# A change to a kernel

A Trainium2 kernel in raw Bass. Each change is traced through the code before it is run; then its result is given, and at the end why.

## The inputs

From the reference program:

~~~python
kernel_name = 'mk_conv_seq_d2_conv_nhwc512_r4_353f43'
~~~

The reference program's inputs, by name, type and shape:

~~~text
x: float32 [8, 16, 16, 128]
L0_conv_gn_scale: float32 [128]
L0_conv_gn_bias: float32 [128]
L0_conv_wq: float32 [128, 128]
L0_conv_bq: float32 [128]
L0_conv_wk: float32 [128, 128]
L0_conv_bk: float32 [128]
L0_conv_wv: float32 [128, 128]
L0_conv_bv: float32 [128]
L0_conv_wo: float32 [128, 128]
L0_conv_bo: float32 [128]
L1_conv_w_qkv: float32 [128, 384]
L1_conv_b_qkv: float32 [384]
L1_conv_w_out: float32 [128, 128]
L1_conv_b_out: float32 [128]
L1_conv_gamma: float32 [1, 1, 1, 128]
L1_conv_beta: float32 [1, 1, 1, 128]
~~~

## The kernel

This version passes the check below.

~~~python
from contextlib import ExitStack
import concourse.bass as bass
from concourse import mybir
F32 = mybir.dt.float32
F32R = mybir.dt.float32r
ALU = mybir.AluOpType
ACT = mybir.ActivationFunctionType
AX_X = mybir.AxisListType.X
GROUPS = 32
HEADS = 8
EPS = 1e-05
def build(nc, x, gn_scale, gn_bias, wq, bq, wk, bk, wv, bv, wo, bo, w_qkv, b_qkv, w_out, b_out, gamma, beta, out):
    B, H, W, C = x.shape
    L = H * W
    P = 128
    J = L // P
    HD = C // HEADS
    GC = C // GROUPS
    SCALE = float(C) ** -0.5
    X_LOADS = [(0, 2), (2, 4), (4, 6), (6, 8)]
    STAT_SETS = [(0, 2), (2, 8)]
    assert C == P and J == 2 and B == 8
    x_d = x.rearrange("b h w c -> b (h w) c").rearrange("b (p j) c -> b p (j c)", j=J)
    y_d = out.rearrange("b h w c -> b (h w) c").rearrange("b (p j) c -> b p (j c)", j=J)
    with ExitStack() as ctx:
        def sb(name, shape, dt=F32):
            return ctx.enter_context(nc.sbuf_tensor(name, shape, dt))
        def ps(name, shape):
            return ctx.enter_context(nc.psum_tensor(name, shape, F32))
        def sem(name):
            return ctx.enter_context(nc.semaphore(name))
        ident = sb("ident", [P, P])
        group_neg = sb("group_neg", [P, P])
        head_mask = sb("head_mask", [P, P])
        wq_s, wk_s, wv_s, wo_s = (sb(n, [P, C]) for n in ("wq_s", "wk_s", "wv_s", "wo_s"))
        w1 = sb("w1", [P, 3, C])
        w1_hi = sb("w1_hi", [P, 3, C], F32R)
        w1_lo = sb("w1_lo", [P, 3, C], F32R)
        wout_s = sb("wout_s", [P, C])
        wout_sig = sb("wout_sig", [P, C])
        VECS = 11
        GNS, GNB, BQ, BV, BO, BQ1, BK1, BV1, BOUT, GAMMA, BETA = range(VECS)
        EARLY = BQ + 1
        vec_rows = sb("vec_rows", [VECS, C])
        turned = sb("turned", [P, 3 * C])
        wqT, wkT, wvT = (turned[:, n * C:(n + 1) * C] for n in range(3))
        vec = sb("vec", [P, VECS])
        ones = sb("ones", [P, P])
        bo_diag, bq1_diag, sig_diag, yb_diag = (sb(n, [P, C]) for n in ("bo_diag", "bq1_diag", "sig_diag", "yb_diag"))
        bq1_b = sb("bq1_b", [P, C])
        a_hi = sb("a_hi", [P, C], F32R)
        a_lo = sb("a_lo", [P, C], F32R)
        a_bias = sb("a_bias", [P, 1])
        wvo = sb("wvo", [P, C])
        bvb = sb("bvb", [P, C])
        bv1b = sb("bv1b", [P, C])
        val_bias = sb("val_bias", [P, C])
        y_bias = sb("y_bias", [P, C])
        sig_e, sig_d, sig, yb_t, yb_u = (sb(n, [P, 1]) for n in ("sig_e", "sig_d", "sig", "yb_t", "yb_u"))
        neg_half = sb("neg_half", [P, B])
        table_load = sb("table_load", [P, 1])
        def row(v, a=1):
            return v.rearrange("(a c) -> a c", a=a)
        LATE_VECTORS = [(BV, row(bv)), (BO, row(bo)), (BQ1, row(b_qkv, 3)), (BOUT, row(b_out)),
                        (GAMMA, gamma.rearrange("a b c d -> (a b c) d")), (BETA, beta.rearrange("a b c d -> (a b c) d"))]
        x_all = sb("x_all", [P, B, J * C])
        xT_all = sb("xT_all", [P, B, L])
        x1b_all = sb("x1b_all", [P, B, J * C])
        y_all = sb("y_all", [P, B, J * C])
        stats = sb("stats", [P, B, 6])
        mv = sb("mv", [P, B, 2])
        dev = sb("dev", [P, B])
        dev2 = sb("dev2", [P, B])
        var_t = sb("var_t", [P, B])
        var_g = sb("var_g", [P, B])
        rstd = sb("rstd", [P, B])
        gn_a = sb("gn_a", [P, B])
        neg_mean = sb("neg_mean", [P, B])
        gn_ba = sb("gn_ba", [P, B])
        gn_b = sb("gn_b", [P, B])
        hT = sb("hT", [P, L])
        hT_hi = sb("hT_hi", [P, L], F32R)
        hT_lo = sb("hT_lo", [P, L], F32R)
        uT_hi = sb("uT_hi", [P, L], F32R)
        uT_lo = sb("uT_lo", [P, L], F32R)
        vals = sb("vals", [P, J, C + 1])
        neg_smax = sb("neg_smax", [P, J])
        probs = sb("probs", [P, J, L])
        probsT = sb("probsT", [P, J, L])
        inv_sum = sb("inv_sum", [P, J])
        x1 = sb("x1", [P, J * C])
        x1T_hi = sb("x1T_hi", [P, L], F32R)
        x1T_lo = sb("x1T_lo", [P, L], F32R)
        neg_kmax = sb("neg_kmax", [P, 1])
        kT_exp = sb("kT_exp", [P, L])
        k_sum = sb("k_sum", [P, 1])
        k_inv = sb("k_inv", [P, 1])
        k_exp = sb("k_exp", [P, J * C])
        v1 = sb("v1", [P, J, C])
        q_b = sb("q_b", [P, J, C])
        q_max = sb("q_max", [P, J * HEADS])
        q_sh = sb("q_sh", [P, J * C])
        q_exp = sb("q_exp", [P, J * C])
        q_sum = sb("q_sum", [P, J * HEADS])
        q_inv = sb("q_inv", [P, J * HEADS])
        q_sm = sb("q_sm", [P, J * C])
        qT = sb("qT", [P, L])
        ctxT = sb("ctxT", [P, C])
        m_s = sb("m_s", [P, C])
        b_u = ps("b_u", [P, 512])
        b_val = ps("b_val", [P, 512])
        b_s = ps("b_s", [P, 512])
        b_att = ps("b_att", [P, 512])
        b_k = ps("b_k", [P, 512])
        b_qv = ps("b_qv", [P, 512])
        b_q = ps("b_q", [P, 512])
        b_y = ps("b_y", [P, 512])
        u_ps = b_u[:, 0:L]
        val_ps = b_val[:, 0:J * C].rearrange("p (j c) -> p j c", j=J)
        s_ps = b_s[:, :].rearrange("p (j l) -> p j l", j=J)
        att_ps = b_att[:, 0:J * (C + 1)].rearrange("p (j c) -> p j c", j=J)
        x1T_ps, kT_ps, k_ps = b_k[:, 0:L], b_k[:, L:2 * L], b_k[:, 0:L]
        qv_ps = b_qv[:, :].rearrange("p (j a c) -> p j a c", j=J, a=2)
        qT_ps = b_q[:, 0:L]
        ctx_ps, m_ps, y_ps = b_y[:, 0:C], b_y[:, C:2 * C], b_y[:, 2 * C:2 * C + J * C]
        XT_BANKS = [b_y, b_q, b_qv, b_k]
        xT_ps = [b[:, 0:L] for b in XT_BANKS]
        wT_ps, vecT_ps, a_ps, fold_ps, rows_ps = b_s, b_att, b_u, b_val, b_q
        val_bias_ps = b_att[:, C:2 * C]
        stat_ps = [b_val, b_y]
        x_in = [sem(f"x_in{n}") for n in range(len(X_LOADS))]
        qk_in, vo_in, w1_in, wout_in, vec_in, gn_in = (
            sem(n) for n in ("qk_in", "vo_in", "w1_in", "wout_in", "vec_in", "gn_in"))
        ones_ready = sem("ones_ready")
        zero_set, pool_set, ident_ready, group_ready, heads_ready, pow_ready = (
            sem(n) for n in ("zero_set", "pool_set", "ident_ready", "group_ready", "heads_ready", "pow_ready"))
        xT_done, stats_done, xT_copied = sem("xT_done"), sem("stats_done"), sem("xT_copied")
        wT_done, wT_copied, vecT_done, vec_ready = sem("wT_done"), sem("wT_copied"), sem("vecT_done"), sem("vec_ready")
        dve_own, pool_own = sem("dve_own"), sem("pool_own")
        stat_free, mean_copied, vecT_free, sig_ready = (
            sem(n) for n in ("stat_free", "mean_copied", "vecT_free", "sig_ready"))
        gnT_done, scales_ready, w1_hi_ready, val_bias_done, val_bias_ready = (
            sem(n) for n in ("gnT_done", "scales_ready", "w1_hi_ready", "val_bias_done", "val_bias_ready"))
        mv_ready, mean_done, dev_ready, var_done, var_ready = (
            sem(n) for n in ("mv_ready", "mean_done", "dev_ready", "var_done", "var_ready"))
        a_done, a_hi_ready, a_lo_ready, diag_ready, fold_done, fold_ready, w1_split = (
            sem(n) for n in ("a_done", "a_hi_ready", "a_lo_ready", "diag_ready", "fold_done", "fold_ready", "w1_split"))
        sig_exp, sig_diag_ready, sig_rows, wout_ready, y_rows_done, rows_ready = (
            sem(n) for n in ("sig_exp", "sig_diag_ready", "sig_rows", "wout_ready", "y_rows_done", "rows_ready"))
        h_ready, h_hi_ready, h_lo_ready = sem("h_ready"), sem("h_hi_ready"), sem("h_lo_ready")
        u_done, u_hi_ready, u_lo_ready = sem("u_done"), sem("u_hi_ready"), sem("u_lo_ready")
        val_done, val_ready = sem("val_done"), sem("val_ready")
        s_done, smax_ready, probs_ready = sem("s_done"), sem("smax_ready"), sem("probs_ready")
        pT_done, pT_ready, att_done = sem("pT_done"), sem("pT_ready"), sem("att_done")
        inv_ready, x1_ready, x1b_ready = sem("inv_ready"), sem("x1_ready"), sem("x1b_ready")
        x1T_done, x1T_hi_ready, x1T_lo_ready = sem("x1T_done"), sem("x1T_hi_ready"), sem("x1T_lo_ready")
        kT_done, kmax_ready, kexp_ready = sem("kT_done"), sem("kmax_ready"), sem("kexp_ready")
        kinv_ready, k_done, k_ready = sem("kinv_ready"), sem("k_done"), sem("k_ready")
        qv_done, v_ready, qb_ready, qmax_ready = sem("qv_done"), sem("v_ready"), sem("qb_ready"), sem("qmax_ready")
        qsh_ready, qexp_ready, qsum_ready, qinv_ready, q_ready = (
            sem(n) for n in ("qsh_ready", "qexp_ready", "qsum_ready", "qinv_ready", "q_ready"))
        qT_done, qT_ready, ctx_done, ctx_ready = sem("qT_done"), sem("qT_ready"), sem("ctx_done"), sem("ctx_ready")
        m_done, m_ready, y_done, y_ready = sem("m_done"), sem("m_ready"), sem("y_done"), sem("y_ready")
        stored = sem("stored")
        def active(b):
            return not isinstance(b, int) or 0 <= b < B
        def ready(eng, signal, b):
            eng.wait_ge(signal, b + 1)
        def freed(eng, signal, b):
            if not isinstance(b, int) or b > 0:
                eng.wait_ge(signal, b)
        def at(b, n):
            return isinstance(b, int) and b == n
        DEPTH = 4
        def pipeline(eng, step):
            for i in range(DEPTH + 1):
                step(i)
            with eng.Fori(DEPTH + 1, B) as i:
                step(i)
            for i in range(B, B + DEPTH):
                step(i)
        own_count = {}
        def own(eng, signal, ins):
            own_count[signal.name] = own_count.get(signal.name, 0) + 1
            ins.then_inc(signal, 1)
            eng.wait_ge(signal, own_count[signal.name])
        block = ctx.enter_context(nc.Block())
        @block.sync
        def _(sp):
            def load_x(n):
                a, b = X_LOADS[n]
                sp.dma_start(x_all[:, a:b, :], x_d[a:b].rearrange("b p f -> p b f")).then_inc(x_in[n], 16)
            def load_vec(r, v, signal):
                sp.dma_start(vec_rows[r:r + v.shape[0], :], v).then_inc(signal, 16)
            load_x(0)
            sp.dma_start(wq_s[:, :], wq).then_inc(qk_in, 16)
            sp.dma_start(wk_s[:, :], wk).then_inc(qk_in, 16)
            load_x(1)
            for r, v in ((GNS, gn_scale), (GNB, gn_bias), (BQ, bq)):
                load_vec(r, row(v), gn_in)
            load_x(2)
            sp.dma_start(wv_s[:, :], wv).then_inc(vo_in, 16)
            sp.dma_start(wo_s[:, :], wo).then_inc(vo_in, 16)
            for r, v in LATE_VECTORS:
                load_vec(r, v, vec_in)
            load_x(3)
            sp.dma_start(w1[:, :, :], w_qkv.rearrange("k (a c) -> k a c", a=3)).then_inc(w1_in, 16)
            sp.dma_start(wout_s[:, :], w_out).then_inc(wout_in, 16)
            with sp.Fori(0, B) as b:
                ready(sp, y_ready, b)
                sp.dma_start(y_d[b], y_all[:, b, :]).then_inc(stored, 16)
            sp.wait_ge(stored, 16 * B)
        @block.gpsimd
        def _(pool):
            pool.memset(ident[:, :], 0.0).then_inc(zero_set, 1)
            pool.wait_ge(zero_set, 1)
            pool.affine_select(out=ident[:, :], in_=ident[:, :], compare_op=ALU.not_equal, fill=1.0, base=0,
                               pattern=[[-1, P]], channel_multiplier=1).then_inc(ident_ready, 1)
            pool.memset(neg_half[:, :], -0.5)
            pool.memset(group_neg[:, :], -1.0 / GC)
            pool.memset(head_mask[:, :], 1.0).then_inc(pool_set, 1)
            n = 1
            for square, side, signal in ((group_neg, GC, group_ready), (head_mask, HD, heads_ready)):
                v = square[:, :].rearrange("p (g s) -> p g s", s=side)
                pool.wait_ge(pool_set, n)
                pool.affine_select(out=v, in_=v, compare_op=ALU.is_ge, fill=0.0, base=0,
                                   pattern=[[-side, C // side], [0, side]],
                                   channel_multiplier=1).then_inc(pool_set, 1)
                n += 1
                pool.wait_ge(pool_set, n)
                pool.affine_select(out=v, in_=v, compare_op=ALU.is_ge, fill=0.0, base=side - 1,
                                   pattern=[[side, C // side], [0, side]],
                                   channel_multiplier=-1).then_inc(signal, 1)
            pool.memset(vals[:, :, C:C + 1], 1.0)
            pool.memset(ones[:, :], 1.0).then_inc(ones_ready, 1)
            def inv_std(n):
                a, b = STAT_SETS[n]
                pool.wait_ge(var_ready, n + 1)
                pool.tensor_tensor(rstd[:, a:b], var_g[:, a:b], neg_half[:, a:b], ALU.pow).then_inc(pow_ready, 1)
            def set_deviations_1():
                a, b = STAT_SETS[1]
                pool.wait_ge(mean_copied, 1)
                pool.wait_ge(mv_ready, b)
                own(pool, pool_own, pool.tensor_tensor(dev[:, a:b], mv[:, a:b, 0], neg_mean[:, a:b], ALU.add))
                own(pool, pool_own, pool.tensor_tensor(dev2[:, a:b], dev[:, a:b], dev[:, a:b], ALU.mult))
                pool.tensor_tensor(var_t[:, a:b], dev2[:, a:b], mv[:, a:b, 1], ALU.add).then_inc(dev_ready, 1)
            def set_scales_1():
                a, b = STAT_SETS[1]
                pool.wait_ge(pow_ready, 2)
                own(pool, pool_own, pool.tensor_tensor(gn_a[:, a:b], rstd[:, a:b],
                                                       vec[:, GNS:GNS + 1].to_broadcast([P, b - a]), ALU.mult))
                own(pool, pool_own, pool.tensor_tensor(gn_ba[:, a:b], neg_mean[:, a:b], gn_a[:, a:b], ALU.mult))
                pool.tensor_tensor(gn_b[:, a:b], gn_ba[:, a:b], vec[:, GNB:GNB + 1].to_broadcast([P, b - a]),
                                   ALU.add).then_inc(scales_ready, 1)
            def spread(out, v):
                return pool.tensor_copy(out[:, :], vec[:, v:v + 1].to_broadcast([P, C]))
            def diagonal(out, column):
                return pool.tensor_tensor(out[:, :], ident[:, :], column.to_broadcast([P, C]), ALU.mult)
            inv_std(0)
            pool.wait_ge(vec_ready, 1)
            diagonal(bo_diag, vec[:, BO:BO + 1])
            spread(bvb, BV).then_inc(diag_ready, 1)
            spread(bv1b, BV1)
            diagonal(bq1_diag, vec[:, BQ1:BQ1 + 1]).then_inc(diag_ready, 1)
            def h_lo(b):
                if active(b):
                    ready(pool, h_hi_ready, b)
                    ready(pool, h_ready, b)
                    freed(pool, s_done, b)
                    if at(b, 0):
                        return
                    pool.tensor_tensor(hT_lo[:, :], hT[:, :], hT_hi[:, :].bitcast(F32),
                                       ALU.subtract).then_inc(h_lo_ready, 1)
            def x1_plus_bias(b):
                if active(b):
                    ready(pool, x1_ready, b)
                    if at(b, 0):
                        pool.wait_ge(rows_ready, 1)
                    pool.tensor_tensor(x1b_all[:, b, :].rearrange("p (j c) -> p j c", j=J),
                                       x1[:, :].rearrange("p (j c) -> p j c", j=J),
                                       y_bias[:, :].unsqueeze(1).to_broadcast([P, J, C]),
                                       ALU.add).then_inc(x1b_ready, 1)
            def q_shift(b):
                if active(b):
                    ready(pool, qmax_ready, b)
                    freed(pool, qexp_ready, b)
                    pool.tensor_tensor(q_sh[:, :].rearrange("p (g d) -> p g d", d=HD),
                                       q_b[:, :, :].rearrange("p j (h d) -> p (j h) d", d=HD),
                                       q_max[:, :].unsqueeze(2).to_broadcast([P, J * HEADS, HD]),
                                       ALU.subtract).then_inc(qsh_ready, 1)
            def q_normal(b):
                if active(b):
                    ready(pool, qinv_ready, b)
                    freed(pool, qT_done, b)
                    pool.tensor_tensor(q_sm[:, :].rearrange("p (g d) -> p g d", d=HD),
                                       q_exp[:, :].rearrange("p (g d) -> p g d", d=HD),
                                       q_inv[:, :].unsqueeze(2).to_broadcast([P, J * HEADS, HD]),
                                       ALU.mult).then_inc(q_ready, 1)
            def step(i):
                h_lo(i)
                if at(i, 0):
                    set_deviations_1()
                if at(i, 1):
                    inv_std(1)
                    set_scales_1()
                q_normal(i - 3)
                x1_plus_bias(i - 2)
                q_shift(i - 2)
            pipeline(pool, step)
        @block.scalar
        def _(act):
            act.wait_ge(ident_ready, 1)
            act.activation(table_load[:, :], ident[:, 0:1], ACT.Exp)
            def xT_copy(b):
                act.wait_ge(stats_done, b + 1)
                act.activation(xT_all[:, b, :], xT_ps[b % len(XT_BANKS)], ACT.Copy).then_inc(xT_copied, 1)
            xT_copy(0)
            xT_copy(1)
            act.wait_ge(wT_done, 1)
            act.activation(turned[:, 0:2 * C], wT_ps[:, 0:2 * C], ACT.Copy).then_inc(wT_copied, 1)
            xT_copy(2)
            act.wait_ge(a_done, 1)
            act.activation(a_hi[:, :], a_ps[:, 0:C], ACT.Copy, scale=SCALE).then_inc(a_hi_ready, 1)
            xT_copy(3)
            act.wait_ge(wT_done, 2)
            act.activation(wvT, wT_ps[:, 2 * C:3 * C], ACT.Copy).then_inc(wT_copied, 1)
            xT_copy(4)
            def fold_copies():
                act.wait_ge(fold_done, 1)
                act.activation(a_bias[:, :], fold_ps[:, 2 * C:2 * C + 1], ACT.Copy, scale=SCALE).then_inc(fold_ready, 1)
                act.activation(wvo[:, :], fold_ps[:, 0:C], ACT.Copy).then_inc(fold_ready, 1)
            def vec_copy():
                act.wait_ge(vecT_done, 1)
                act.activation(vec[:, EARLY:VECS], vecT_ps[:, EARLY:VECS], ACT.Copy).then_inc(vec_ready, 1)
                act.wait_ge(vec_ready, 1)
                act.activation(sig_e[:, :], vec[:, GAMMA:GAMMA + 1], ACT.Exp, scale=-1.0).then_inc(sig_exp, 1)
            def val_bias_copy():
                act.wait_ge(val_bias_done, 1)
                act.activation(val_bias[:, :], val_bias_ps, ACT.Copy).then_inc(val_bias_ready, 1)
            def w1_high():
                act.wait_ge(w1_in, 16)
                act.activation(w1_hi[:, :, :], w1[:, :, :], ACT.Copy).then_inc(w1_hi_ready, 1)
            def sigmoid_diagonals():
                act.wait_ge(sig_ready, 1)
                act.activation(sig_diag[:, :], ident[:, :], ACT.Copy, scale=sig[:, :])
                act.activation(yb_diag[:, :], ident[:, :], ACT.Copy, scale=yb_u[:, :]).then_inc(sig_diag_ready, 1)
            def stat_copies():
                a, b = STAT_SETS[1]
                act.wait_ge(mean_done, 2)
                act.activation(neg_mean[:, a:b], stat_ps[1][:, a:b], ACT.Copy).then_inc(mean_copied, 1)
            def var_copies():
                a, b = STAT_SETS[1]
                act.wait_ge(var_done, 2)
                act.activation(var_g[:, a:b], stat_ps[1][:, B + a:B + b], ACT.Copy, scale=-1.0,
                               bias=EPS).then_inc(var_ready, 1)
            def xT_copies(a, z):
                for b in range(a, z):
                    xT_copy(b)
            def h_high(b):
                if active(b):
                    for n, (first, _) in enumerate(STAT_SETS):
                        if at(b, first):
                            act.wait_ge(scales_ready, n + 1)
                    freed(act, s_done, b)
                    act.activation(hT_hi[:, :], xT_all[:, b, :], ACT.Identity, scale=gn_a[:, bass.ds(b, 1)],
                                   bias=gn_b[:, bass.ds(b, 1)]).then_inc(h_hi_ready, 1)
            def u_high(b):
                if active(b):
                    ready(act, u_done, b)
                    if at(b, 0):
                        act.wait_ge(fold_ready, 1)
                    freed(act, s_done, b)
                    act.activation(uT_hi[:, :], u_ps, ACT.Identity, bias=a_bias[:, :]).then_inc(u_hi_ready, 1)
            def s_exp(b):
                if active(b):
                    ready(act, smax_ready, b)
                    freed(act, pT_done, b)
                    for j in range(J):
                        e = act.activation(probs[:, j, :], s_ps[:, j, :], ACT.Exp, bias=neg_smax[:, j:j + 1])
                    e.then_inc(probs_ready, 1)
            def pT_copy(b):
                if active(b):
                    ready(act, pT_done, b)
                    freed(act, att_done, b)
                    act.activation(probsT[:, :, :], s_ps, ACT.Copy).then_inc(pT_ready, 1)
            def x1T_high(b):
                if active(b):
                    ready(act, x1T_done, b)
                    freed(act, qv_done, b)
                    act.activation(x1T_hi[:, :], x1T_ps, ACT.Copy).then_inc(x1T_hi_ready, 1)
            def k_exp_t(b):
                if active(b):
                    ready(act, kmax_ready, b)
                    freed(act, k_done, b)
                    freed(act, kinv_ready, b)
                    act.activation(kT_exp[:, :], kT_ps, ACT.Exp, bias=neg_kmax[:, :],
                                   accum_out=k_sum[:, :]).then_inc(kexp_ready, 1)
            def v_copy(b):
                if active(b):
                    ready(act, qb_ready, b)
                    freed(act, ctx_done, b)
                    act.activation(v1[:, :, :], qv_ps[:, :, 1, :], ACT.Copy).then_inc(v_ready, 1)
            def k_copy(b):
                if active(b):
                    ready(act, k_done, b)
                    freed(act, ctx_done, b)
                    act.activation(k_exp[:, :], k_ps, ACT.Copy).then_inc(k_ready, 1)
            def q_exp_n(b):
                if active(b):
                    ready(act, qsh_ready, b)
                    freed(act, q_ready, b)
                    act.activation(q_exp[:, :], q_sh[:, :], ACT.Exp).then_inc(qexp_ready, 1)
            def m_copy(b):
                if active(b):
                    ready(act, m_done, b)
                    ready(act, kinv_ready, b)
                    freed(act, y_done, b)
                    act.activation(m_s[:, :], m_ps, ACT.Copy, scale=k_inv[:, :]).then_inc(m_ready, 1)
            def qT_copy(b):
                if active(b):
                    ready(act, qT_done, b)
                    freed(act, y_done, b)
                    act.activation(qT[:, :], qT_ps, ACT.Copy).then_inc(qT_ready, 1)
            def step(i):
                h_high(i)
                if at(i, 0):
                    fold_copies()
                x1T_high(i - 2)
                s_exp(i - 1)
                if at(i - 1, 0):
                    var_copies()
                    w1_high()
                pT_copy(i - 1)
                k_exp_t(i - 2)
                m_copy(i - 3)
                u_high(i)
                if at(i, 0):
                    vec_copy()
                    xT_copies(5, B)
                    val_bias_copy()
                    stat_copies()
                if at(i, 1):
                    sigmoid_diagonals()
                qT_copy(i - 3)
                k_copy(i - 2)
                v_copy(i - 2)
                q_exp_n(i - 2)
            pipeline(act, step)
        @block.vector
        def _(dve):
            def channel_stats(b):
                dve.wait_ge(xT_done, b + 1)
                dve.bn_stats(stats[:, b, :], xT_ps[b % len(XT_BANKS)]).then_inc(stats_done, 1)
            def set_means(n):
                a, b = STAT_SETS[n]
                dve.wait_ge(stats_done, b)
                for k in range(a, b):
                    dve.bn_aggr(mv[:, k, :], stats[:, k, :]).then_inc(mv_ready, 1)
            def set_deviations(n):
                a, b = STAT_SETS[n]
                dve.wait_ge(mean_done, n + 1)
                own(dve, dve_own, dve.tensor_tensor(dev[:, a:b], mv[:, a:b, 0], stat_ps[n][:, a:b], ALU.add))
                own(dve, dve_own, dve.tensor_tensor(dev2[:, a:b], dev[:, a:b], dev[:, a:b], ALU.mult))
                dve.tensor_tensor(var_t[:, a:b], dev2[:, a:b], mv[:, a:b, 1], ALU.add).then_inc(dev_ready, 1)
            def set_variances(n):
                a, b = STAT_SETS[n]
                dve.wait_ge(var_done, n + 1)
                dve.tensor_scalar(var_g[:, a:b], stat_ps[n][:, B + a:B + b], -1.0, EPS,
                                  ALU.mult, ALU.add).then_inc(var_ready, 1)
                dve.tensor_copy(neg_mean[:, a:b], stat_ps[n][:, a:b]).then_inc(stat_free, 1)
            def set_scales(n):
                a, b = STAT_SETS[n]
                dve.wait_ge(pow_ready, n + 1)
                own(dve, dve_own, dve.tensor_scalar(gn_a[:, a:b], rstd[:, a:b], vec[:, GNS:GNS + 1], None, ALU.mult))
                own(dve, dve_own, dve.tensor_tensor(gn_ba[:, a:b], neg_mean[:, a:b], gn_a[:, a:b], ALU.mult))
                dve.tensor_scalar(gn_b[:, a:b], gn_ba[:, a:b], vec[:, GNB:GNB + 1], None,
                                  ALU.add).then_inc(scales_ready, 1)
            def more_stats(a, z):
                for b in range(a, z):
                    channel_stats(b)
            more_stats(0, 2)
            set_means(0)
            channel_stats(2)
            set_deviations(0)
            channel_stats(3)
            set_variances(0)
            dve.wait_ge(gnT_done, 1)
            dve.tensor_copy(vec[:, 0:EARLY], vecT_ps[:, 0:EARLY]).then_inc(vecT_free, 1)
            dve.wait_ge(a_hi_ready, 1)
            dve.scalar_tensor_tensor(out=a_lo[:, :], in0=a_ps[:, 0:C], scalar=SCALE, in1=a_hi[:, :].bitcast(F32),
                                     op0=ALU.mult, op1=ALU.subtract).then_inc(a_lo_ready, 1)
            channel_stats(4)
            dve.wait_ge(vecT_free, 1)
            set_scales(0)
            def h_norm(b):
                if active(b):
                    for n, (first, _) in enumerate(STAT_SETS):
                        if at(b, first):
                            dve.wait_ge(scales_ready, n + 1)
                    freed(dve, val_done, b)
                    freed(dve, h_lo_ready, b)
                    dve.tensor_scalar(hT[:, :], xT_all[:, b, :], gn_a[:, bass.ds(b, 1)], gn_b[:, bass.ds(b, 1)],
                                      ALU.mult, ALU.add).then_inc(h_ready, 1)
                    if at(b, 0):
                        dve.wait_ge(h_hi_ready, 1)
                        dve.wait_ge(h_ready, 1)
                        dve.tensor_tensor(hT_lo[:, :], hT[:, :], hT_hi[:, :].bitcast(F32),
                                          ALU.subtract).then_inc(h_lo_ready, 1)
            def u_low(b):
                if active(b):
                    ready(dve, u_hi_ready, b)
                    freed(dve, s_done, b)
                    dve.scalar_tensor_tensor(out=uT_lo[:, :], in0=u_ps, scalar=a_bias[:, :],
                                             in1=uT_hi[:, :].bitcast(F32), op0=ALU.add,
                                             op1=ALU.subtract).then_inc(u_lo_ready, 1)
            def val_copy(b):
                if active(b):
                    ready(dve, val_done, b)
                    freed(dve, att_done, b)
                    if at(b, 0):
                        dve.wait_ge(val_bias_ready, 1)
                    dve.tensor_tensor(vals[:, :, 0:C], val_ps, val_bias[:, :].unsqueeze(1).to_broadcast([P, J, C]),
                                      ALU.add).then_inc(val_ready, 1)
            def s_max(b):
                if active(b):
                    ready(dve, s_done, b)
                    freed(dve, probs_ready, b)
                    dve.tensor_reduce(neg_smax[:, :], s_ps, AX_X, ALU.max, negate=True).then_inc(smax_ready, 1)
            def x1_rows(b):
                if active(b):
                    ready(dve, att_done, b)
                    dve.reciprocal(inv_sum[:, :], att_ps[:, :, C]).then_inc(inv_ready, 1)
                    ready(dve, inv_ready, b)
                    freed(dve, x1T_done, b)
                    freed(dve, x1b_ready, b)
                    for j in range(J):
                        r = dve.scalar_tensor_tensor(out=x1[:, j * C:(j + 1) * C], in0=att_ps[:, j, 0:C],
                                                     scalar=inv_sum[:, j:j + 1],
                                                     in1=x_all[:, b, j * C:(j + 1) * C],
                                                     op0=ALU.mult, op1=ALU.add)
                    r.then_inc(x1_ready, 1)
            def x1T_low(b):
                if active(b):
                    ready(dve, x1T_hi_ready, b)
                    freed(dve, qv_done, b)
                    dve.tensor_tensor(x1T_lo[:, :], x1T_ps, x1T_hi[:, :].bitcast(F32),
                                      ALU.subtract).then_inc(x1T_lo_ready, 1)
            def k_max(b):
                if active(b):
                    ready(dve, kT_done, b)
                    freed(dve, kexp_ready, b)
                    dve.tensor_reduce(neg_kmax[:, :], kT_ps, AX_X, ALU.max, negate=True).then_inc(kmax_ready, 1)
            def k_recip(b):
                if active(b):
                    ready(dve, kexp_ready, b)
                    freed(dve, m_ready, b)
                    dve.reciprocal(k_inv[:, :], k_sum[:, :]).then_inc(kinv_ready, 1)
            def q_bias(b):
                if active(b):
                    ready(dve, qv_done, b)
                    freed(dve, qsh_ready, b)
                    dve.tensor_tensor(q_b[:, :, :], qv_ps[:, :, 0, :],
                                      bq1_b[:, :].unsqueeze(1).to_broadcast([P, J, C]), ALU.add).then_inc(qb_ready, 1)
            def q_maxima(b):
                if active(b):
                    ready(dve, qb_ready, b)
                    dve.tensor_reduce(q_max[:, :], q_b[:, :, :].rearrange("p j (h d) -> p (j h) d", d=HD),
                                      AX_X, ALU.max).then_inc(qmax_ready, 1)
            def q_sums(b):
                if active(b):
                    ready(dve, qexp_ready, b)
                    dve.tensor_reduce(q_sum[:, :], q_exp[:, :].rearrange("p (g d) -> p g d", d=HD),
                                      AX_X, ALU.add).then_inc(qsum_ready, 1)
                    ready(dve, qsum_ready, b)
                    freed(dve, q_ready, b)
                    dve.reciprocal(q_inv[:, :], q_sum[:, :]).then_inc(qinv_ready, 1)
            def ctx_mask(b):
                if active(b):
                    ready(dve, ctx_done, b)
                    freed(dve, m_done, b)
                    if at(b, 0):
                        dve.wait_ge(heads_ready, 1)
                    dve.tensor_tensor(ctxT[:, :], ctx_ps, head_mask[:, :], ALU.mult).then_inc(ctx_ready, 1)
            def y_rows(b):
                if active(b):
                    ready(dve, y_done, b)
                    ready(dve, x1b_ready, b)
                    dve.tensor_tensor(y_all[:, b, :], y_ps, x1b_all[:, b, :], ALU.add).then_inc(y_ready, 1)
            def w1_low():
                dve.wait_ge(w1_in, 16)
                dve.wait_ge(w1_hi_ready, 1)
                dve.tensor_tensor(w1_lo[:, :, :], w1[:, :, :], w1_hi[:, :, :].bitcast(F32),
                                   ALU.subtract).then_inc(w1_split, 1)
            def set_sigmoid():
                dve.wait_ge(sig_exp, 1)
                own(dve, dve_own, dve.tensor_scalar(sig_d[:, :], sig_e[:, :], 1.0, None, ALU.add))
                own(dve, dve_own, dve.reciprocal(sig[:, :], sig_d[:, :]))
                own(dve, dve_own, dve.tensor_tensor(yb_t[:, :], vec[:, BOUT:BOUT + 1], sig[:, :], ALU.mult))
                dve.tensor_tensor(yb_u[:, :], yb_t[:, :], vec[:, BETA:BETA + 1], ALU.add).then_inc(sig_ready, 1)
            def set_wout():
                dve.wait_ge(wout_in, 16)
                dve.wait_ge(sig_rows, 1)
                dve.tensor_copy(bq1_b[:, :], rows_ps[:, C:2 * C])
                dve.tensor_tensor(wout_sig[:, :], wout_s[:, :], rows_ps[:, 0:C], ALU.mult).then_inc(wout_ready, 1)
            def set_y_bias():
                dve.wait_ge(y_rows_done, 1)
                dve.tensor_copy(y_bias[:, :], rows_ps[:, 2 * C:3 * C]).then_inc(rows_ready, 1)
            def step(i):
                s_max(i - 1)
                if at(i - 1, 1):
                    set_wout()
                y_rows(i - 4)
                x1T_low(i - 2)
                h_norm(i)
                q_sums(i - 3)
                ctx_mask(i - 3)
                k_max(i - 2)
                if at(i - 2, 0):
                    set_y_bias()
                val_copy(i - 1)
                if at(i - 1, 0):
                    set_sigmoid()
                    w1_low()
                q_bias(i - 2)
                q_maxima(i - 2)
                u_low(i)
                if at(i, 0):
                    more_stats(5, B)
                    set_means(1)
                k_recip(i - 2)
                x1_rows(i - 1)
            pipeline(dve, step)
        @block.tensor
        def _(pe):
            def x_transposes(b):
                for n, (a, z) in enumerate(X_LOADS):
                    if b == a:
                        pe.wait_ge(x_in[n], 16)
                if b >= len(XT_BANKS):
                    pe.wait_ge(xT_copied, b - len(XT_BANKS) + 1)
                for j in range(J):
                    t = pe.transpose(xT_ps[b % len(XT_BANKS)][:, j * P:(j + 1) * P], x_all[:, b, j * C:(j + 1) * C], ident[:, :])
                t.then_inc(xT_done, 1)
            def means(n):
                a, b = STAT_SETS[n]
                pe.wait_ge(mv_ready, b)
                if n:
                    pe.wait_ge(xT_copied, B)
                pe.matmul(stat_ps[n][:, a:b], group_neg[:, :], mv[:, a:b, 0], start=True, stop=True).then_inc(mean_done, 1)
            def variances(n):
                a, b = STAT_SETS[n]
                pe.wait_ge(dev_ready, n + 1)
                pe.matmul(stat_ps[n][:, B + a:B + b], group_neg[:, :], var_t[:, a:b],
                          start=True, stop=True).then_inc(var_done, 1)
            pe.wait_ge(ident_ready, 1)
            x_transposes(0)
            x_transposes(1)
            pe.wait_ge(qk_in, 32)
            pe.transpose(wT_ps[:, 0:C], wq_s[:, :], ident[:, :])
            pe.transpose(wT_ps[:, C:2 * C], wk_s[:, :], ident[:, :]).then_inc(wT_done, 1)
            x_transposes(2)
            pe.wait_ge(group_ready, 1)
            means(0)
            pe.wait_ge(wT_copied, 1)
            pe.matmul(a_ps[:, 0:C], wqT, wkT, start=True, stop=True).then_inc(a_done, 1)
            x_transposes(3)
            variances(0)
            pe.wait_ge(gn_in, 16 * EARLY)
            pe.transpose(vecT_ps[:, 0:EARLY], vec_rows[0:EARLY, :], ident[0:EARLY, 0:EARLY]).then_inc(gnT_done, 1)
            x_transposes(4)
            pe.wait_ge(vo_in, 32)
            pe.wait_ge(stat_free, 1)
            pe.transpose(wT_ps[:, 2 * C:3 * C], wv_s[:, :], ident[:, :]).then_inc(wT_done, 1)
            pe.wait_ge(vecT_free, 1)
            pe.matmul(fold_ps[:, 2 * C:2 * C + 1], wkT, vec[:, BQ:BQ + 1], start=True, stop=True)
            pe.wait_ge(wT_copied, 2)
            pe.matmul(fold_ps[:, 0:C], wvT, wo_s[:, :], start=True, stop=True).then_inc(fold_done, 1)
            def vec_transpose():
                pe.wait_ge(vec_in, 16 * len(LATE_VECTORS))
                pe.transpose(vecT_ps[:, 0:VECS], vec_rows[:, :], ident[0:VECS, 0:VECS]).then_inc(vecT_done, 1)
            def val_bias_rows():
                pe.wait_ge(diag_ready, 1)
                pe.wait_ge(ones_ready, 1)
                pe.matmul(val_bias_ps, bvb[:, :], wo_s[:, :], start=True, stop=False)
                pe.matmul(val_bias_ps, ones[:, :], bo_diag[:, :], start=False, stop=True).then_inc(val_bias_done, 1)
            def sigmoid_rows():
                pe.wait_ge(diag_ready, 2)
                pe.wait_ge(sig_diag_ready, 1)
                pe.matmul(rows_ps[:, 0:C], ones[:, :], sig_diag[:, :], start=True, stop=True)
                pe.matmul(rows_ps[:, C:2 * C], ones[:, :], bq1_diag[:, :], start=True, stop=True).then_inc(sig_rows, 1)
            def y_bias_rows():
                pe.wait_ge(wout_ready, 1)
                pe.matmul(rows_ps[:, 2 * C:3 * C], bv1b[:, :], wout_sig[:, :], start=True, stop=False)
                pe.matmul(rows_ps[:, 2 * C:3 * C], ones[:, :], yb_diag[:, :], start=False, stop=True).then_inc(y_rows_done, 1)
            def split_product(out_ps, w_hi, w_lo, m_hi, m_lo):
                pe.matmul(out_ps, w_hi, m_hi, start=True, stop=False)
                pe.matmul(out_ps, w_hi, m_lo, start=False, stop=False)
                return pe.matmul(out_ps, w_lo, m_hi, start=False, stop=True)
            def u_product(b):
                if active(b):
                    ready(pe, h_lo_ready, b)
                    ready(pe, h_hi_ready, b)
                    if at(b, 0):
                        pe.wait_ge(a_lo_ready, 1)
                    freed(pe, u_lo_ready, b)
                    split_product(u_ps, a_hi[:, :], a_lo[:, :], hT_hi[:, :], hT_lo[:, :]).then_inc(u_done, 1)
            def val_product(b):
                if active(b):
                    ready(pe, h_ready, b)
                    if at(b, 0):
                        pe.wait_ge(fold_ready, 2)
                    freed(pe, val_ready, b)
                    for j in range(J):
                        m = pe.matmul(val_ps[:, j, :], hT[:, j * P:(j + 1) * P], wvo[:, :], start=True, stop=True)
                    m.then_inc(val_done, 1)
            def s_product(b):
                if active(b):
                    ready(pe, u_lo_ready, b)
                    ready(pe, u_hi_ready, b)
                    freed(pe, pT_ready, b)
                    for j in range(J):
                        rows = slice(j * P, (j + 1) * P)
                        m = split_product(s_ps[:, j, :], uT_hi[:, rows], uT_lo[:, rows], hT_hi[:, :], hT_lo[:, :])
                    m.then_inc(s_done, 1)
            def p_transposes(b):
                if active(b):
                    ready(pe, probs_ready, b)
                    for k in range(J):
                        for j in range(J):
                            t = pe.transpose(s_ps[:, k, j * P:(j + 1) * P], probs[:, j, k * P:(k + 1) * P], ident[:, :])
                    t.then_inc(pT_done, 1)
            def att_product(b):
                if active(b):
                    ready(pe, pT_ready, b)
                    ready(pe, val_ready, b)
                    freed(pe, x1_ready, b)
                    for j in range(J):
                        for k in range(J):
                            m = pe.matmul(att_ps[:, j, :], probsT[:, k, j * P:(j + 1) * P], vals[:, k, :],
                                          start=(k == 0), stop=(k == J - 1))
                    m.then_inc(att_done, 1)
            def x1_transposes(b):
                if active(b):
                    ready(pe, x1_ready, b)
                    freed(pe, k_ready, b)
                    for j in range(J):
                        t = pe.transpose(x1T_ps[:, j * P:(j + 1) * P], x1[:, j * C:(j + 1) * C], ident[:, :])
                    t.then_inc(x1T_done, 1)
            def kT_product(b):
                if active(b):
                    ready(pe, x1T_lo_ready, b)
                    ready(pe, x1T_hi_ready, b)
                    if at(b, 0):
                        pe.wait_ge(w1_split, 1)
                    split_product(kT_ps, w1_hi[:, 1, :], w1_lo[:, 1, :], x1T_hi[:, :], x1T_lo[:, :]).then_inc(kT_done, 1)
            def qv_product(b):
                if active(b):
                    freed(pe, v_ready, b)
                    freed(pe, qb_ready, b)
                    for j in range(J):
                        rows = slice(j * P, (j + 1) * P)
                        m = split_product(qv_ps[:, j, :, :], x1T_hi[:, rows], x1T_lo[:, rows],
                                          w1_hi[:, 0:3:2, :], w1_lo[:, 0:3:2, :])
                    m.then_inc(qv_done, 1)
            def k_transposes(b):
                if active(b):
                    ready(pe, kexp_ready, b)
                    for j in range(J):
                        t = pe.transpose(k_ps[:, j * P:(j + 1) * P], kT_exp[:, j * P:(j + 1) * P], ident[:, :])
                    t.then_inc(k_done, 1)
            def ctx_product(b):
                if active(b):
                    ready(pe, v_ready, b)
                    ready(pe, k_ready, b)
                    if at(b, 0):
                        pe.wait_ge(var_ready, 2)
                    freed(pe, y_ready, b)
                    for j in range(J):
                        m = pe.matmul(ctx_ps, v1[:, j, :], k_exp[:, j * C:(j + 1) * C],
                                      start=(j == 0), stop=(j == J - 1))
                    m.then_inc(ctx_done, 1)
            def m_product(b):
                if active(b):
                    ready(pe, ctx_ready, b)
                    pe.matmul(m_ps, ctxT[:, :], wout_sig[:, :], start=True, stop=True).then_inc(m_done, 1)
            def q_transposes(b):
                if active(b):
                    ready(pe, q_ready, b)
                    if at(b, 0):
                        pe.wait_ge(rows_ready, 1)
                    freed(pe, qT_ready, b)
                    for j in range(J):
                        t = pe.transpose(qT_ps[:, j * P:(j + 1) * P], q_sm[:, j * C:(j + 1) * C], ident[:, :])
                    t.then_inc(qT_done, 1)
            def y_product(b):
                if active(b):
                    ready(pe, qT_ready, b)
                    ready(pe, m_ready, b)
                    for j in range(J):
                        m = pe.matmul(y_ps[:, j * C:(j + 1) * C], qT[:, j * P:(j + 1) * P], m_s[:, :],
                                      start=True, stop=True)
                    m.then_inc(y_done, 1)
            def step(i):
                y_product(i - 4)
                x1_transposes(i - 2)
                val_product(i - 1)
                if at(i - 1, 0):
                    variances(1)
                ctx_product(i - 3)
                kT_product(i - 2)
                if at(i - 2, 0):
                    y_bias_rows()
                p_transposes(i - 1)
                qv_product(i - 2)
                m_product(i - 3)
                u_product(i)
                if at(i, 0):
                    vec_transpose()
                    x_transposes(5)
                    x_transposes(6)
                    x_transposes(7)
                q_transposes(i - 3)
                att_product(i - 1)
                k_transposes(i - 2)
                s_product(i)
                if at(i, 0):
                    val_bias_rows()
                    means(1)
                if at(i, 1):
                    sigmoid_rows()
            pipeline(pe, step)
_INS = ["x", "L0_conv_gn_scale", "L0_conv_gn_bias", "L0_conv_wq", "L0_conv_bq", "L0_conv_wk", "L0_conv_bk",
        "L0_conv_wv", "L0_conv_bv", "L0_conv_wo", "L0_conv_bo", "L1_conv_w_qkv", "L1_conv_b_qkv", "L1_conv_w_out",
        "L1_conv_b_out", "L1_conv_gamma", "L1_conv_beta"]
def kernel(**inputs):
    import numpy as np
    import concourse.bacc as bacc
    from concourse.bass_utils import run_bass_kernel_spmd
    nc = bacc.Bacc("TRN2", target_bir_lowering=False, num_devices=1)
    arrays, args = {}, []
    for name in _INS:
        a = np.ascontiguousarray(inputs[name])
        arrays[f"in_{name}"] = a
        args.append(nc.dram_tensor(f"in_{name}", a.shape, mybir.dt.from_np(a.dtype), kind="ExternalInput").ap())
    y = nc.dram_tensor("out_y", inputs["x"].shape, F32, kind="ExternalOutput").ap()
    build(nc, *args, y)
    r = run_bass_kernel_spmd(nc, [arrays], core_ids=[0])
    return r.results[0]["out_y"]
~~~

## The check

Each version is built for the chip and then run in the instruction-level simulator with its race detector on. The run must end, and the outputs must be finite and agree with the reference within bounds. A version can fail by a data race, a semaphore race, a deadlock, NaN or inf, wrong values, a read of memory that it has not written, or a refusal by the build. The simulator fills memory that was never written with NaN and refuses most reads of bytes that still belong to an earlier tile. The race detector takes semaphore waits and drains, with what follows from them, as order. Queue order serves between TensorE's matmuls and transposes, except in the row-tile case below; on another engine it does not order a compute instruction's write after an earlier compute instruction's read, whatever the distance. It also counts as data races, when nothing orders them, two engines on one PSUM bank and 32-partition quadrant, reads included; two matmuls from different row tiles of one tiling mode into one bank and quadrant; and two Pool instructions in which different Q7 cores both read or both write the same 16 partitions, the cores being counted from each operand's start partition. A wait on an engine's compute instruction covers its earlier compute instructions. Most reads of SBUF or PSUM bytes last written under another tensor's name are refused, padding included.

## Change 1, to the kernel above

~~~diff
--- before.py
+++ after.py
@@ -107,6 +107,7 @@
         qT = sb("qT", [P, L])
         ctxT = sb("ctxT", [P, C])
         m_s = sb("m_s", [P, C])
+        rest = sb("rest", [P, L], F32R)
         b_u = ps("b_u", [P, 512])
         b_val = ps("b_val", [P, 512])
         b_s = ps("b_s", [P, 512])
@@ -162,6 +163,7 @@
         qT_done, qT_ready, ctx_done, ctx_ready = sem("qT_done"), sem("qT_ready"), sem("ctx_done"), sem("ctx_ready")
         m_done, m_ready, y_done, y_ready = sem("m_done"), sem("m_ready"), sem("y_done"), sem("y_ready")
         stored = sem("stored")
+        rest_set = sem("rest_set")
         def active(b):
             return not isinstance(b, int) or 0 <= b < B
         def ready(eng, signal, b):
@@ -478,6 +480,7 @@
             def more_stats(a, z):
                 for b in range(a, z):
                     channel_stats(b)
+            dve.memset(rest[:, :], 0.0).then_inc(rest_set, 1)
             more_stats(0, 2)
             set_means(0)
             channel_stats(2)
@@ -652,6 +655,11 @@
                 pe.wait_ge(dev_ready, n + 1)
                 pe.matmul(stat_ps[n][:, B + a:B + b], group_neg[:, :], var_t[:, a:b],
                           start=True, stop=True).then_inc(var_done, 1)
+            def turn_over(n):
+                for _ in range(n):
+                    pe.matmul(b_u[:, L:2 * L], rest[:, 0:P], rest[:, :], start=True, stop=True)
+            pe.wait_ge(rest_set, 1)
+            turn_over(11)
             pe.wait_ge(ident_ready, 1)
             x_transposes(0)
             x_transposes(1)
@@ -659,11 +667,13 @@
             pe.transpose(wT_ps[:, 0:C], wq_s[:, :], ident[:, :])
             pe.transpose(wT_ps[:, C:2 * C], wk_s[:, :], ident[:, :]).then_inc(wT_done, 1)
             x_transposes(2)
+            turn_over(2)
             pe.wait_ge(group_ready, 1)
             means(0)
             pe.wait_ge(wT_copied, 1)
             pe.matmul(a_ps[:, 0:C], wqT, wkT, start=True, stop=True).then_inc(a_done, 1)
             x_transposes(3)
+            turn_over(2)
             variances(0)
             pe.wait_ge(gn_in, 16 * EARLY)
             pe.transpose(vecT_ps[:, 0:EARLY], vec_rows[0:EARLY, :], ident[0:EARLY, 0:EARLY]).then_inc(gnT_done, 1)
@@ -675,6 +685,7 @@
             pe.matmul(fold_ps[:, 2 * C:2 * C + 1], wkT, vec[:, BQ:BQ + 1], start=True, stop=True)
             pe.wait_ge(wT_copied, 2)
             pe.matmul(fold_ps[:, 0:C], wvT, wo_s[:, :], start=True, stop=True).then_inc(fold_done, 1)
+            turn_over(8)
             def vec_transpose():
                 pe.wait_ge(vec_in, 16 * len(LATE_VECTORS))
                 pe.transpose(vecT_ps[:, 0:VECS], vec_rows[:, :], ident[0:VECS, 0:VECS]).then_inc(vecT_done, 1)
~~~

### Trace

1. The diff, hunk by hunk.
   - It adds `rest`, SBUF [128, 256] F32R, 1 KiB per partition.
   - It adds the semaphore `rest_set`.
   - DVE gets `memset(rest, 0.0).then_inc(rest_set, 1)` as its first instruction.
   - PE gets `turn_over(n)`: n matmuls into `b_u[:, L:2 * L]`, columns 256 to 511 of bank `b_u`, followed by `pe.wait_ge(rest_set, 1)` and `turn_over(11)`.
   - `turn_over(2)` follows `x_transposes(2)`.
   - `turn_over(2)` follows `x_transposes(3)`.
   - `turn_over(8)` follows the fold matmul.

2. Operand legality. `rest[:, 0:P]` is the stationary operand, [128, 128] F32R, and `rest[:, :]` is the moving operand, [128, 256] F32R. The output is [128, 256] fp32, 1024 bytes at byte 1024 of a 2048-byte bank. It ends at 2048, inside `b_u` ([P, 512]). Both operands share a dtype, as in `split_product`, and the DVE memset writes all 256 columns under the name `rest`. The shapes are legal and the bytes are written.

3. Is `rest` written before it is read? PE waits `rest_set` >= 1, and the only increment is the memset's. DVE waits on nothing before that memset, so no cycle can form. Later matmuls only read `rest`, and no instruction rewrites it. The semaphore has one increment and one waiter, so the count is clean.

4. Who else uses bank `b_u`? `a_ps` is `b_u`, and its columns 0:128 are written by the matmul that increments `a_done`. ACT reads them in `act.activation(a_hi[:, :], a_ps[:, 0:C], ...)`, and DVE reads them in the `a_lo` `scalar_tensor_tensor`. `u_ps` is `b_u[:, 0:L]`, written by `u_product` and read by `u_high` and `u_low`. The columns are disjoint from `turn_over`'s, but the Trainium skill's page on PSUM says engines collide by bank and quadrant, not by address, and disjoint columns still collide.

5. `turn_over(11)`. PE has issued nothing earlier, and ACT and DVE touch `b_u` only after `a_done`. The PE writes complete before `a_done`, since that matmul follows in PE order. No conflict arises.

6. `turn_over(2)` after `x_transposes(2)`. The `a_done` matmul is still ahead, so the same order holds and no reader of `b_u` exists yet. This one is clean too.

7. `turn_over(2)` after `x_transposes(3)`. PE order is: wait `wT_copied` >= 1, the `a_ps` matmul with `a_done` = 1, `x_transposes(3)`, then two writes to `b_u`. Does anything in between wait for ACT's read? In `x_transposes(3)`, b = 3 equals no first element of `X_LOADS` (0, 2, 4, 6), and `if b >= len(XT_BANKS)` is 3 >= 4, false. It therefore holds no wait at all.
   - ACT runs `act.wait_ge(a_done, 1)` and then reads `a_ps`, at the earliest just as PE starts the two transposes and the new matmuls.
   - The only signal from that read is `a_hi_ready`, waited on by DVE and not by PE.
   - Nothing orders ACT's read of `b_u` with PE's writes to it, in all four quadrants.
   - DVE's read for `a_lo` comes after `a_hi_ready`, and PE has no wait on it either.

   This is a bank conflict.

8. `turn_over(8)` after `fold_done`. PE's waits by then include `stat_free` >= 1, `vecT_free` >= 1 and `wT_copied` >= 2. The second `wT_copied` increment is on ACT after `a_hi`, so ACT's read is covered here. The DVE `a_lo` instruction comes after the `vecT_free` increment, and its own signal `a_lo_ready` is waited on only in `u_product(0)`, which follows. DVE's read of `b_u` and these eight writes are therefore unordered as well.

9. Later trips. `u_product(0)` waits `a_lo_ready`, and its writes follow `turn_over(8)` on PE. ACT and DVE read `u_ps` only after `u_done`, so no added write meets them. For b = 4 or 7 the bank is used as before, because `turn_over` never appears in `step`.

10. Could the values change? The new matmuls have `start=True`, which clears `has_written` bits but not data. `a_ps` is a finished single matmul, so its data stay. `u_product` starts with `start=True` itself. Zeros land only in columns that no instruction reads, so in program order the values would be unchanged.

11. Weighing. Deadlock, semaphore order, space and operands all close. The conflict in step 7 holds on every schedule as an absence of order, and it comes first; step 8 is a second instance. The forecast is a data race on PSUM bank `b_u`, between PE's `turn_over(2)` after `x_transposes(3)` and ACT's read of `a_ps` (with DVE's `a_lo` read too).

Verdict before the run: it fails with a data race (chance of passing: 3 in 100).

### Result

The version was refused by the build.

~~~text
AssertionError: memset: ap has dtype dt.float32r, which MEMSET cannot write (the compiler back end fails NEFF generation with NCC_IXCG864, an ISA check); memset a float32 bitcast of the access pattern instead, ap.bitcast(dt.float32), which fills it with the constant's float32 bits (a float32r matmul truncates the low 12 mantissa bits of whatever the tile holds)
  line 857, in kernel: build(nc, *args, y)
  line 451, in build: @block.vector
  line 483, in _: dve.memset(rest[:, :], 0.0).then_inc(rest_set, 1)
~~~

## Trying a fix

The build refuses `dve.memset(rest[:, :], 0.0)`: the change declares `rest` as `F32R`, and MEMSET cannot write float32r. The kernel's other F32R tensors are written by `activation` or arithmetic, so this memset is the only such place. The repair can write the zeros through `bitcast(F32)` and keep the matmul operands F32R.

Behind it stand the races of steps 7 and 8: `turn_over` writes `b_u` while ACT or DVE may read `a_ps`. A wait for `a_lo_ready` before `variances(0)` would deadlock, since DVE needs `gnT_done` first. Bank `b_q` suits both late calls: `wT_copied` >= 1 covers ACT's copies 0 and 1, and through `stats_done` DVE's reads. The first two calls stay in `b_u`, because `b_q` has unfinished readers after `x_transposes(2)`.

~~~diff
--- before.py
+++ after.py
@@ -481,5 +481,5 @@
                 for b in range(a, z):
                     channel_stats(b)
-            dve.memset(rest[:, :], 0.0).then_inc(rest_set, 1)
+            dve.memset(rest[:, :].bitcast(F32), 0.0).then_inc(rest_set, 1)
             more_stats(0, 2)
             set_means(0)
@@ -656,7 +656,7 @@
                 pe.matmul(stat_ps[n][:, B + a:B + b], group_neg[:, :], var_t[:, a:b],
                           start=True, stop=True).then_inc(var_done, 1)
-            def turn_over(n):
+            def turn_over(n, bank=b_u):
                 for _ in range(n):
-                    pe.matmul(b_u[:, L:2 * L], rest[:, 0:P], rest[:, :], start=True, stop=True)
+                    pe.matmul(bank[:, L:2 * L], rest[:, 0:P], rest[:, :], start=True, stop=True)
             pe.wait_ge(rest_set, 1)
             turn_over(11)
@@ -674,5 +674,5 @@
             pe.matmul(a_ps[:, 0:C], wqT, wkT, start=True, stop=True).then_inc(a_done, 1)
             x_transposes(3)
-            turn_over(2)
+            turn_over(2, b_q)
             variances(0)
             pe.wait_ge(gn_in, 16 * EARLY)
@@ -686,5 +686,5 @@
             pe.wait_ge(wT_copied, 2)
             pe.matmul(fold_ps[:, 0:C], wvT, wo_s[:, :], start=True, stop=True).then_inc(fold_done, 1)
-            turn_over(8)
+            turn_over(8, b_q)
             def vec_transpose():
                 pe.wait_ge(vec_in, 16 * len(LATE_VECTORS))
~~~

The bitcast gives MEMSET a float32 output, and zero bits are the same in both types. The two late calls write `b_q` after its first readers and before `x_transposes(5)`, whose readers wait for `xT_done`, so neither meets a reader. Every later group in `b_q` starts afresh, and no semaphore count changes. The main risk is a build rule on F32R operands written through a float32 view, which the message's own advice makes unlikely. Chance of passing: 92 in 100.

The patched version passed the check.

The run confirms the bitcast and the patch as a whole under the check, but it was not run on a chip. The patch cures the fault and keeps all 23 matmuls. No run tested the bank change alone, so the races are not proven by a run. The reason given for "The first two calls stay in `b_u`" holds for the second call only: `turn_over(11)` precedes every reader of `b_q` too. Bank `b_att` would also serve all four calls.

## Why change 1 failed

The rule that decides the case comes from the message: the builder judges MEMSET by the dtype of the access pattern it writes, whatever the constant. It does so while the `@block.vector` body is traced, before any order between engines is examined. Before the change the build had nothing to refuse here, because every memset of the kernel wrote an F32 tensor.

On a chip. The build refuses this version, so no program exists and nothing reaches a chip.

The trace in hindsight. Step 2 went wrong. It compared the matmul operands with `split_product`, then said of the memset only that it "writes all 256 columns under the name `rest`" and closed with "The shapes are legal". The dtype of the memset's output was assumed legal. Step 11 repeated the error with "operands all close", and ranked an ordering fault above anything the build decides first.

Steps 7 and 8 were not tested, since the build refused the version. Step 8 stands on the code, and so does step 7 for ACT's read. DVE's `a_lo` read does not belong to the conflict of step 7, although that step and the last words of step 11 count it in: DVE executes `dve.wait_ge(gnT_done, 1)` before that read, and the transpose that increments `gnT_done` follows those two matmuls in PE order. A race on `b_u` is likely in a version with the bitcast alone. The patched version lacks it: before its writes to `b_q`, PE has waited `wT_copied` >= 1, which covers the bank's earlier reads, and the bank's later readers wait for later PE work.

To carry over. When a change adds a memset of a float32r tensor, check the dtype of the written access pattern as well as the matmul operands; the builder refuses a float32r access pattern there, and a float32 bitcast of it passes. Settle such build checks before weighing a possible race.
